# A change to a kernel

A Trainium2 kernel in raw Bass. Each change is traced through the code before it is run; then its result is given, and at the end why.

## The inputs

From the reference program:

~~~python
kernel_name = 'mk_dlrm_tower_d1_rec_r8_3c10ce'
~~~

The reference program's inputs, by name, type and shape:

~~~text
dense_ctx: float32 [2048, 16]
ids: int32 [2048, 39]
tbl_0: float32 [1000, 64]
tbl_1: float32 [12500, 64]
tbl_2: float32 [125000, 64]
tbl_3: float32 [12500, 64]
tbl_4: float32 [1000, 64]
tbl_5: float32 [1250, 64]
tbl_6: float32 [1250, 64]
tbl_7: float32 [125000, 64]
tbl_8: float32 [1250, 64]
tbl_9: float32 [12500, 64]
tbl_10: float32 [125000, 64]
tbl_11: float32 [1000, 64]
tbl_12: float32 [12500, 64]
tbl_13: float32 [12500, 64]
tbl_14: float32 [12500, 64]
tbl_15: float32 [1000, 64]
tbl_16: float32 [1250, 64]
tbl_17: float32 [1000, 64]
tbl_18: float32 [1000, 64]
tbl_19: float32 [12500, 64]
tbl_20: float32 [1000, 64]
tbl_21: float32 [1000, 64]
tbl_22: float32 [12500, 64]
tbl_23: float32 [1000, 64]
tbl_24: float32 [1000, 64]
tbl_25: float32 [1250, 64]
tbl_26: float32 [1000, 64]
tbl_27: float32 [1250, 64]
tbl_28: float32 [1000, 64]
tbl_29: float32 [1250, 64]
tbl_30: float32 [1000, 64]
tbl_31: float32 [1000, 64]
tbl_32: float32 [1000, 64]
tbl_33: float32 [1000, 64]
tbl_34: float32 [1250, 64]
tbl_35: float32 [1000, 64]
tbl_36: float32 [1000, 64]
tbl_37: float32 [1000, 64]
tbl_38: float32 [1000, 64]
W_top1: float32 [757, 512]
b_top1: float32 [512]
W_top2: float32 [512, 256]
b_top2: float32 [256]
W_top3: float32 [256, 1]
~~~

## The kernel

This version passes the check below. Lines that stand in the diff are not repeated here, as marked.

~~~python
import concourse.bass as bass
from concourse import mybir
from contextlib import ExitStack
VOCABS = [1000, 12500, 125000, 12500, 1000, 1250, 1250, 125000, 1250, 12500, 125000, 1000, 12500,
          12500, 12500, 1000, 1250, 1000, 1000, 12500, 1000, 1000, 12500, 1000, 1000, 1250, 1000,
          1250, 1000, 1250, 1000, 1000, 1000, 1000, 1250, 1000, 1000, 1000, 1000]
BATCH = 2048
DIM = 64
P = 128
NF = len(VOCABS)
NPAIR = NF * (NF - 1) // 2
NDENSE = 16
H1, H2 = 512, 256
R = 32
KINDS = [dict(vocab=1000, q=32, fpg=4), dict(vocab=1250, q=40, fpg=3)]
A_FIELDS = [f for f, v in enumerate(VOCABS) if v == 1000]
B_FIELDS = [f for f, v in enumerate(VOCABS) if v == 1250]
SMALL = A_FIELDS + B_FIELDS
NS = len(SMALL)
GROUPS = []
for fields, kind in ((A_FIELDS, KINDS[0]), (B_FIELDS, KINDS[1])):
    for first in range(0, len(fields), kind["fpg"]):
        n = min(kind["fpg"], len(fields) - first)
        GROUPS.append((kind["q"], n, len(fields) * 0 + first + (0 if kind is KINDS[0] else len(A_FIELDS)),
                       n * kind["q"]))
NG = len(GROUPS)
NGA = sum(g[0] == 32 for g in GROUPS)
MEDIUM = [f for f, v in enumerate(VOCABS) if v == 12500]
MR, MQ = 100, 125
DENSE_MEDIUM = MEDIUM[:1]
GATHERED = MEDIUM[1:] + [f for f, v in enumerate(VOCABS) if v == 125000]
NGAT = len(GATHERED)
ORDER = SMALL + DENSE_MEDIUM + GATHERED
NL = NS + 1
POS = {f: i for i, f in enumerate(ORDER)}
TILES = BATCH // P
# ... lines 37 to 48 stand in the diff
          c_field, c_part, c_pow2, c_onehot, c_select, c_ident, y_out):
    fp32, bf16, fp16, i32 = mybir.dt.float32, mybir.dt.bfloat16, mybir.dt.float16, mybir.dt.int32
    u32 = mybir.dt.uint32
    ALU = mybir.AluOpType
    ACT = mybir.ActivationFunctionType
    AX = mybir.AxisListType
    ctx = ExitStack()
    with ctx:
        def sb(name, shape, dt):
            return ctx.enter_context(nc.sbuf_tensor(name, shape, dt))
        def sem(name):
            return ctx.enter_context(nc.semaphore(name))
        ids_s = sb("ids_s", [P, TILES, NF], i32)
        ids_f = sb("ids_f", [NL, BATCH], i32)
# ... lines 63 to 69 stand in the diff
        mrows = sb("mrows", [MQ, MR * DIM], fp32)
        sums = sb("sums", [P, NG * R + MR], fp32)
# ... lines 72 to 87 stand in the diff
        s_parts = sb("s_parts", [SK, CHUNK], bf16)
        rowv = sb("rowv", [P, 2, CHUNK], fp32)
        z = sb("z", [P, KC - 1, CHUNK], fp32)
        zlast = sb("zlast", [LAST_K, BATCH], fp32)
        w1_s = sb("w1_s", [P, KC, H1], fp32)
        w2_s = sb("w2_s", [P, H1 // P, H2], fp32)
        w3_s = sb("w3_s", [P, H2 // P], fp32)
        b1_s = sb("b1_s", [P, H1 // P], fp32)
        b2_s = sb("b2_s", [P, H2 // P], fp32)
        h1_s = sb("h1_s", [P, H1 // P, CHUNK], fp32)
# ... lines 98 to 105 stand in the diff
        ld_part = sem("ld_part")
        ld_pow2 = sem("ld_pow2")
        ld_onehot = sem("ld_onehot")
        ld_select = sem("ld_select")
        ld_ident = sem("ld_ident")
        ld_rows = [sem(f"ld_rows{g}") for g in range(NG)]
        ld_mrows = [sem(f"ld_mrows{i}") for i in range(2)]
        ld_w = sem("ld_w")
        ld_dense = sem("ld_dense")
        quot_clear = sem("quot_clear")
        sums_clear = sem("sums_clear")
        prep = sem("prep")
        quot_ready = sem("quot_ready")
        bcast_ready = sem("bcast_ready")
        hot_ready = sem("hot_ready")
        mhot_ready = sem("mhot_ready")
        blocks_ready = sem("blocks_ready")
        looked_mm = sem("looked_mm")
# ... lines 124 to 135 stand in the diff
        cut_b_ready = sem("cut_b_ready")
        parts_ready = sem("parts_ready")
        select_ready = sem("select_ready")
        rowv_ready = sem("rowv_ready")
        z_ready = sem("z_ready")
        h1_ready = sem("h1_ready")
        h1_relu = sem("h1_relu")
        h2_ready = sem("h2_ready")
        h2_relu = sem("h2_relu")
        y_ready = sem("y_ready")
        y_copied = sem("y_copied")
# ... lines 147 to 153 stand in the diff
        def _(sp):
            nc.sync.sem_inc(y_stored, 16)
            sp.dma_start(ids_f[:, :], ids_field).then_inc(ld_ids, 16)
# ... lines 157 to 172 stand in the diff
        def _(pool):
            pool.wait_ge(ld_ids_s, 16)
            with nc.gpsimd.Fori(0, CHUNKS // SLOTS) as it:
                for s in range(SLOTS):
                    pool.wait_ge(grows_used[s], it + 1)
                    nc.gpsimd.tensor_copy(
                        index[:, s, :, :], ids_s[:, bass.ds(it * (SLOTS * TPC) + s * TPC, TPC), NL:NF]
                    ).then_inc(index_ready, 1)
                    pool.wait_ge(index_ready, s + 1)
                    for t in range(TPC):
                        for j in range(NGAT):
                            nc.gpsimd.indirect_dma_start(
                                out=grows[:, s, t, j, :], out_offset=None, in_=gathered[j],
                                in_offset=bass.IndirectOffsetOnAxis(ap=index[:, s, t, j:j + 1].bitcast(u32), axis=0),
                            ).then_inc(gathered_in[s], 16)
                nc.gpsimd.sem_clear(index_ready)
# ... lines 189 to 240 stand in the diff
            def link(ins):
                chain[0] += 1
                ins.then_inc(prep, 1)
                dve.wait_ge(prep, chain[0])
# ... lines 245 to 376 stand in the diff
                        pe.wait_ge(hot_ready, b * NG + 1)
                    elif g >= 7:
                        pe.wait_ge(hot_ready, b * NG + g - 5)
                    nc.tensor.matmul(ps[0:used, g % 7, :], onehot_w[:, g, 0:used], quot[:, bass.ds(b * 512, 512)],
                                     start=True, stop=True).then_inc(bcast_ready, 1)
                pe.wait_ge(mhot_ready, b + 1)
                nc.tensor.matmul(ps[0:MQ, 7, :], onehot_w[:, NG, 0:MQ], quot[:, bass.ds(b * 512, 512)],
                                 start=True, stop=True).then_inc(bcast_ready, 1)
# ... lines 385 to 457 stand in the diff
    import concourse.bacc as bacc
    from concourse.bass_utils import run_bass_kernel_spmd
    f32 = np.float32
    arrays = {}
    ids = np.ascontiguousarray(inputs["ids"])[:, ORDER]
    arrays["ids_sample"] = np.ascontiguousarray(ids.reshape(TILES, P, NF).transpose(1, 0, 2))
    arrays["ids_field"] = np.ascontiguousarray(ids[:, :NL].T)
    def filled(f, rows):
        table = np.asarray(inputs[f"tbl_{f}"])
        return np.concatenate([table, table[:rows - table.shape[0]]]).reshape(-1, R * DIM)
    arrays["rows_a"] = np.concatenate([filled(f, 32 * R) for f in A_FIELDS]).reshape(NGA, P, R * DIM)
    arrays["rows_b"] = np.concatenate([filled(f, 40 * R) for f in B_FIELDS])
    arrays["medium"] = np.asarray(inputs[f"tbl_{DENSE_MEDIUM[0]}"]).reshape(MQ, MR * DIM)
    for j, f in enumerate(GATHERED):
        arrays[f"gathered_{j}"] = np.asarray(inputs[f"tbl_{f}"])
    arrays["dense_t"] = np.ascontiguousarray(np.asarray(inputs["dense_ctx"]).T)
    arrays["w1"] = np.asarray(inputs["W_top1"])
    arrays["b1"] = np.ascontiguousarray(np.asarray(inputs["b_top1"]).reshape(H1 // P, P).T)
    arrays["w2"] = np.asarray(inputs["W_top2"])
    arrays["b2"] = np.ascontiguousarray(np.asarray(inputs["b_top2"]).reshape(H2 // P, P).T)
    arrays["w3"] = np.ascontiguousarray(np.asarray(inputs["W_top3"]).reshape(H2 // P, P).T)
    c_field = np.zeros((NL, 2), f32)
    c_field[:, 0], c_field[:, 1] = (R - 1) / 2, 1 / R
    c_field[NS:, 0], c_field[NS:, 1] = (MR - 1) / 2, 1 / MR
    part = np.arange(P)
    c_part = np.zeros((P, 12), f32)
    c_part[:, 0] = part
    for k in range(4):
        c_part[:, 1 + k] = part // 32 == k
    for k in range(3):
# ... lines 488 to 501 stand in the diff
    for n, (i, j) in enumerate(zip(rows, cols)):
        c_select[:, POS[i], 0, n] = 1
        c_select[:, POS[j], 1, n] = 1
    arrays["c_field"], arrays["c_part"], arrays["c_pow2"], arrays["c_onehot"] = c_field, c_part, c_pow2, c_onehot
    arrays["c_select"] = c_select.reshape(SK, 2, KC * P).astype(ml_dtypes.bfloat16)
    arrays["c_ident"] = np.eye(P, dtype=f32)
    nc = bacc.Bacc("TRN2", target_bir_lowering=False, num_devices=1)
    ap = {n: nc.dram_tensor(n, a.shape, mybir.dt.from_np(a.dtype), kind="ExternalInput").ap() for n, a in arrays.items()}
    y = nc.dram_tensor("y_out", (1, BATCH), mybir.dt.float32, kind="ExternalOutput").ap()
    tower(nc, ap["ids_sample"], ap["ids_field"], ap["rows_a"], ap["rows_b"], ap["medium"],
          [ap[f"gathered_{j}"] for j in range(NGAT)], ap["dense_t"], ap["w1"], ap["b1"], ap["w2"], ap["b2"],
          ap["w3"], ap["c_field"], ap["c_part"], ap["c_pow2"], ap["c_onehot"], ap["c_select"], ap["c_ident"], y)
    r = run_bass_kernel_spmd(nc, [arrays], core_ids=[0])
    return r.results[0]["y_out"].reshape(BATCH, 1)
~~~

## The check

Each version is built for the chip and then run in the instruction-level simulator with its race detector on. The run must end, and the outputs must be finite and agree with the reference within bounds. A version can fail by a data race, a semaphore race, a deadlock, NaN or inf, wrong values, a read of memory that it has not written, or a refusal by the build. The simulator fills memory that was never written with NaN and refuses most reads of bytes that still belong to an earlier tile.

## Change 1, to the kernel above

~~~diff
--- before.py
+++ after.py
@@ -37,12 +37,13 @@
 CHUNK = 256
 TPC = CHUNK // P
 CHUNKS = BATCH // CHUNK
-SLOTS = 4
+SLOTS = 2
 RING = 4
 KC = (NPAIR + NDENSE + P - 1) // P
 LAST_PAIRS = NPAIR - (KC - 1) * P
 LAST_K = LAST_PAIRS + NDENSE
 PARTS = 3
+QK = 32 + NS
 SK = PARTS * NF
 ROUND = 12582912.0
 def tower(nc, ids_sample, ids_field, rows_a, rows_b, medium, gathered, dense_t, w1, b1, w2, b2, w3,
@@ -63,7 +64,7 @@
         field_c = sb("field_c", [NL, 2], fp32)
         part_c = sb("part_c", [P, 12], fp32)
         pow2 = sb("pow2", [P, 7], i32)
-        onehot_w = sb("onehot_w", [65, NG + 1, P], fp16)
+        onehot_w = sb("onehot_w", [QK, NG + 1, P], fp16)
         select_w = sb("select_w", [SK, 2, KC * P], bf16)
         ident = sb("ident", [P, P], fp32)
         rows = sb("rows", [P, RING, R * DIM], fp32)
@@ -72,16 +73,15 @@
         rest = sb("rest", [P, NG * R + MR], fp32)
         sum_parts = sb("sum_parts", [P, PARTS, NG * R + MR], bf16)
         blocks = sb("blocks", [P, PARTS, NG, P], bf16)
-        quot = sb("quot", [65, BATCH], fp16)
+        quot = sb("quot", [QK, BATCH], fp16)
         hot = sb("hot", [P, NG + 1, BATCH], bf16)
         mquot = sb("mquot", [P, 2, TILES], fp32)
         mlow = sb("mlow", [P, TILES], i32)
-        bits = sb("bits", [P, 2, 2, NS, 5], i32)
-        mbits = sb("mbits", [P, 2, 2, 7], i32)
-        looked = sb("looked", [P, TILES, NL], fp32)
+        bits = sb("bits", [P, NS, 5], i32)
+        mbits = sb("mbits", [P, 7], i32)
         index = sb("index", [P, SLOTS, TPC, NGAT], i32)
         grows = sb("grows", [P, SLOTS, TPC, NGAT, DIM], fp32)
-        s_all = sb("s_all", [P, TPC, PARTS, NF], fp32)
+        s_all = sb("s_all", [P, TPC, NF], fp32)
         cut_a = sb("cut_a", [SK, CHUNK], bf16)
         rest_a = sb("rest_a", [SK, CHUNK], fp32)
         cut_b = sb("cut_b", [SK, CHUNK], bf16)
@@ -98,8 +98,10 @@
         h2_s = sb("h2_s", [P, H2 // P, CHUNK], fp32)
         y_s = sb("y_s", [1, CHUNK], fp32)
         ps = ctx.enter_context(nc.psum_tensor("ps", [P, 8, 512], fp32))
-        X = [ps[:, 4 * s:4 * s + 4, :].rearrange("p (t b) n -> p t (b n)", t=2) for s in range(2)]
-        B_ROW, B_COL, B_SUM, B_H2 = 4, 5, 6, 7
+        X = ps[:, 0:2, :].rearrange("p b n -> p (b n)")
+        B_H1, B_ROW, B_COL, B_SUM, B_H2 = 2, 4, 5, 6, 7
+        def h1_ps(m):
+            return ps[:, B_H1 + m // 2, m % 2 * CHUNK:(m % 2 + 1) * CHUNK]
         ld_ids = sem("ld_ids")
         ld_ids_s = sem("ld_ids_s")
         ld_field = sem("ld_field")
@@ -124,12 +126,12 @@
         bits_ready = sem("bits_ready")
         small_step = sem("small_step")
         medium_step = sem("medium_step")
-        looked_ready = [sem(f"looked_ready{u}") for u in range(2)]
+        picked = sem("picked")
         index_ready = sem("index_ready")
         gathered_in = [sem(f"gathered_in{s}") for s in range(SLOTS)]
         grows_used = [sem(f"grows_used{s}") for s in range(SLOTS)]
         rows_used = sem("rows_used")
-        s_ready = sem("s_ready")
+        sums_in = sem("sums_in")
         st_ready = sem("st_ready")
         cut_a_ready = sem("cut_a_ready")
         rest_a_ready = sem("rest_a_ready")
@@ -147,7 +149,7 @@
         y_stored = sem("y_stored")
         NW = 7
         QB = BATCH // 512
-        PAIRS = TILES // 2
+        M1, M2 = H1 // P, H2 // P
         NZ = (KC + 1) // 2
         block = ctx.enter_context(nc.Block())
         @block.sync
@@ -157,16 +159,33 @@
             sp.dma_start(field_c[:, :], c_field).then_inc(ld_field, 16)
             sp.dma_start(onehot_w[:, :, :], c_onehot).then_inc(ld_onehot, 16)
             sp.dma_start(part_c[:, :], c_part).then_inc(ld_part, 16)
-            for g, (q, n, first, used) in enumerate(GROUPS):
-                src = rows_a[g, :, :] if q == 32 else rows_b[(first - len(A_FIELDS)) * q:(first - len(A_FIELDS) + n) * q, :]
+            def load_group(g):
+                q, n, first, used = GROUPS[g]
+                at = (first - len(A_FIELDS)) * q
+                src = rows_a[g, :, :] if g < NGA else rows_b[at:at + used, :]
                 if g >= RING:
                     sp.wait_ge(rows_used, g - RING + 1)
                 sp.dma_start(rows[0:used, g % RING, :], src).then_inc(ld_rows[g], 16)
+            for g in range(RING):
+                load_group(g)
             half = MR // 2 * DIM
             for i in range(2):
-                sp.dma_start(mrows[:, i * half:(i + 1) * half], medium[:, i * half:(i + 1) * half]).then_inc(ld_mrows[i], 16)
+                sp.dma_start(mrows[:, i * half:(i + 1) * half],
+                             medium[:, i * half:(i + 1) * half]).then_inc(ld_mrows[i], 16)
+            for g in range(RING, NG):
+                load_group(g)
+            sp.dma_start(ident[:, :], c_ident).then_inc(ld_ident, 16)
+            sp.dma_start(select_w[:, :, :], c_select).then_inc(ld_select, 16)
+            sp.dma_start(zlast[LAST_PAIRS:LAST_K, :], dense_t).then_inc(ld_w, 16)
+            sp.dma_start(b1_s[:, :], b1).then_inc(ld_w, 16)
+            sp.dma_start(b2_s[:, :], b2).then_inc(ld_w, 16)
+            sp.dma_start(w3_s[:, :], w3).then_inc(ld_w, 16)
+            sp.dma_start(w1_s[:, 0:KC - 1, :],
+                         w1[0:(KC - 1) * P, :].rearrange("(c p) n -> p c n", p=P)).then_inc(ld_w, 16)
+            sp.dma_start(w1_s[0:LAST_K, KC - 1, :], w1[(KC - 1) * P:NPAIR + NDENSE, :]).then_inc(ld_w, 16)
+            sp.dma_start(w2_s[:, :, :], w2.rearrange("(c p) n -> p c n", p=P)).then_inc(ld_w, 16)
             with nc.sync.Fori(0, CHUNKS) as c:
-                sp.wait_ge(y_copied, c + 2)
+                sp.wait_ge(y_copied, c + 1)
                 sp.dma_start(y_out[:, bass.ds(c * CHUNK, CHUNK)], y_s[:, :]).then_inc(y_stored, 16)
             sp.wait_ge(y_stored, 16 * CHUNKS + 16)
         @block.gpsimd
@@ -189,52 +208,52 @@
         @block.scalar
         def _(act):
             nc.scalar.sem_inc(hot_ready, 1)
-            nc.scalar.sem_inc(y_copied, 1)
             act.dma_start(ids_s[:, :, :], ids_sample).then_inc(ld_ids_s, 16)
             act.dma_start(pow2[:, :], c_pow2).then_inc(ld_pow2, 16)
-            act.dma_start(ident[:, :], c_ident).then_inc(ld_ident, 16)
-            act.dma_start(select_w[:, :, :], c_select).then_inc(ld_select, 16)
-            act.dma_start(w1_s[:, 0:KC - 1, :], w1[0:(KC - 1) * P, :].rearrange("(c p) n -> p c n", p=P)).then_inc(ld_w, 16)
-            act.dma_start(w1_s[0:LAST_K, KC - 1, :], w1[(KC - 1) * P:NPAIR + NDENSE, :]).then_inc(ld_w, 16)
-            act.dma_start(w2_s[:, :, :], w2.rearrange("(c p) n -> p c n", p=P)).then_inc(ld_w, 16)
-            act.dma_start(w3_s[:, :], w3).then_inc(ld_w, 16)
-            act.dma_start(b1_s[:, :], b1).then_inc(ld_w, 16)
-            act.dma_start(b2_s[:, :], b2).then_inc(ld_w, 16)
-            act.dma_start(zlast[LAST_PAIRS:LAST_K, :], dense_t).then_inc(ld_w, 16)
+            act.wait_ge(ld_part, 16)
             with nc.scalar.Fori(0, QB) as b:
                 for g, (q, n, first, used) in enumerate(GROUPS):
                     act.wait_ge(bcast_ready, b * (NG + 1) + g + 1)
-                    nc.scalar.activation(hot[0:used, g, bass.ds(b * 512, 512)], ps[0:used, g % 7, :],
-                                         ACT.Relu).then_inc(hot_ready, 1)
+                    nc.scalar.activation(hot[0:used, g, bass.ds(b * 512, 512)], ps[0:used, g % 7, :], ACT.Relu,
+                                         bias=part_c[0:used, 10:11] if g < NGA else part_c[0:used, 11:12]
+                                         ).then_inc(hot_ready, 1)
             act.wait_ge(ld_w, 16 * NW)
-            with nc.scalar.Fori(0, CHUNKS) as c:
-                act.wait_ge(st_ready, c + 2)
+            def cut(c):
+                act.wait_ge(st_ready, c + 1)
                 nc.scalar.activation(cut_a[:, :], ps[0:SK, B_SUM, 0:CHUNK], ACT.Copy).then_inc(cut_a_ready, 1)
                 act.wait_ge(rest_a_ready, c + 1)
                 nc.scalar.activation(cut_b[:, :], rest_a[:, :], ACT.Copy).then_inc(cut_b_ready, 1)
-                for k in range(NZ):
-                    act.wait_ge(select_ready, c * NZ + k + 1)
-                    if k > 0:
-                        act.wait_ge(z_ready, c * NZ + k)
-                    if k < NZ - 1:
-                        nc.scalar.activation(rowv[:, :, :], ps[:, B_ROW, :].rearrange("p (a n) -> p a n", a=2),
-                                             ACT.Copy).then_inc(rowv_ready, 2)
-                    else:
-                        nc.scalar.activation(rowv[:, 0, :], ps[:, B_ROW, 0:CHUNK], ACT.Copy).then_inc(rowv_ready, 1)
-                        nc.scalar.activation(rowv[0:LAST_PAIRS, 1, :], ps[0:LAST_PAIRS, B_ROW, CHUNK:],
-                                             ACT.Copy).then_inc(rowv_ready, 1)
-                for m in range(H1 // P):
-                    act.wait_ge(h1_ready, c * (H1 // P) + m + 1)
-                    nc.scalar.activation(h1_s[:, m, :], ps[:, m, 0:CHUNK], ACT.Relu,
-                                         bias=b1_s[:, m:m + 1]).then_inc(h1_relu, 1)
-                for m in range(H2 // P):
-                    act.wait_ge(h2_ready, c * (H2 // P) + m + 1)
-                    nc.scalar.activation(h2_s[:, m, :], ps[:, B_H2 if m == 0 else B_COL, 0:CHUNK], ACT.Relu,
+            def row_factor(c, k):
+                act.wait_ge(select_ready, c * NZ + k + 1)
+                if k < NZ - 1:
+                    nc.scalar.activation(rowv[:, :, :], ps[:, B_ROW, :].rearrange("p (a n) -> p a n", a=2),
+                                         ACT.Copy).then_inc(rowv_ready, 1)
+                else:
+                    nc.scalar.activation(rowv[:, 0, :], ps[:, B_ROW, 0:CHUNK], ACT.Copy)
+                    nc.scalar.activation(rowv[0:LAST_PAIRS, 1, :], ps[0:LAST_PAIRS, B_ROW, CHUNK:],
+                                         ACT.Copy).then_inc(rowv_ready, 1)
+            def layers(c, last):
+                row_factor(c, 1)
+                row_factor(c, 2)
+                for m in range(M1):
+                    act.wait_ge(h1_ready, c * M1 + m + 1)
+                    nc.scalar.activation(h1_s[:, m, :], h1_ps(m), ACT.Relu, bias=b1_s[:, m:m + 1]).then_inc(h1_relu, 1)
+                if not last:
+                    cut(c + 1)
+                for m in range(M2):
+                    act.wait_ge(h2_ready, c * M2 + m + 1)
+                    nc.scalar.activation(h2_s[:, m, :], ps[:, B_H2, m * CHUNK:(m + 1) * CHUNK], ACT.Relu,
                                          bias=b2_s[:, m:m + 1]).then_inc(h2_relu, 1)
+                if not last:
+                    row_factor(c + 1, 0)
                 act.wait_ge(y_ready, c + 1)
                 act.wait_ge(y_stored, (c + 1) * 16)
-                nc.scalar.activation(y_s[:, :], ps[0:1, B_ROW, 0:CHUNK],
-                                     ACT.Copy).then_inc(y_copied, 1)
+                nc.scalar.activation(y_s[:, :], ps[0:1, B_SUM, CHUNK:2 * CHUNK], ACT.Copy).then_inc(y_copied, 1)
+            cut(0)
+            row_factor(0, 0)
+            with nc.scalar.Fori(0, CHUNKS - 1) as c:
+                layers(c, False)
+            layers(CHUNKS - 1, True)
         @block.vector
         def _(dve):
             chain = [0]
@@ -245,132 +264,142 @@
             nc.vector.sem_inc(mhot_ready, 1)
             for s in range(SLOTS):
                 nc.vector.sem_inc(grows_used[s], 1)
-            for u in range(2):
-                nc.vector.sem_inc(looked_ready[u], 1)
             nc.vector.memset(quot[:, :].bitcast(fp32), 0.0).then_inc(quot_clear, 1)
             nc.vector.memset(sums[:, :], 0.0).then_inc(sums_clear, 1)
             dve.wait_ge(quot_clear, 1)
-            nc.vector.memset(quot[64:65, :], 1.0).then_inc(quot_ready, 1)
             dve.wait_ge(ld_ids, 16)
             dve.wait_ge(ld_field, 16)
             link(nc.vector.tensor_scalar(ids_f[:, :].bitcast(fp32), ids_f[:, :], field_c[:, 0:1], field_c[:, 1:2],
                                          ALU.subtract, ALU.mult))
             link(nc.vector.tensor_scalar(quot[0:NL, :], ids_f[:, :].bitcast(fp32), ROUND, ROUND, ALU.add, ALU.subtract))
             nc.vector.tensor_tensor(quot[32:32 + NS, :], quot[0:NS, :], quot[0:NS, :], ALU.mult).then_inc(quot_ready, 1)
+            dve.wait_ge(ld_part, 16)
+            def one_hot_medium(b):
+                dve.wait_ge(bcast_ready, (b + 1) * (NG + 1))
+                nc.vector.tensor_scalar(hot[0:MQ, NG, b * 512:(b + 1) * 512], ps[0:MQ, 7, :], part_c[0:MQ, 0:1],
+                                        None, ALU.is_equal).then_inc(mhot_ready, 1)
+            def sum_group(g):
+                used = GROUPS[g][3]
+                dve.wait_ge(ld_rows[g], 16)
+                nc.vector.tensor_reduce(sums[0:used, g * R:(g + 1) * R],
+                                        rows[0:used, g % RING, :].rearrange("p (r d) -> p r d", d=DIM), AX.X,
+                                        ALU.add).then_inc(rows_used, 1)
+            dve.wait_ge(sums_clear, 1)
+            for g in range(RING):
+                sum_group(g)
+                if g:
+                    one_hot_medium(g - 1)
             dve.wait_ge(ld_ids_s, 16)
             mid = ids_s[:, :, NS]
             link(nc.vector.tensor_scalar(mquot[:, 0, :], mid, (MR - 1) / 2, 1.0 / MR, ALU.subtract, ALU.mult))
             link(nc.vector.tensor_scalar(mquot[:, 1, :], mquot[:, 0, :], ROUND, ROUND, ALU.add, ALU.subtract))
             link(nc.vector.scalar_tensor_tensor(out=mlow[:, :], in0=mquot[:, 1, :], scalar=-float(MR), in1=mid,
                                                 op0=ALU.mult, op1=ALU.add))
-            dve.wait_ge(ld_part, 16)
-            def one_hot_medium(b):
-                dve.wait_ge(bcast_ready, (b + 1) * (NG + 1))
-                nc.vector.tensor_scalar(hot[0:MQ, NG, b * 512:(b + 1) * 512], ps[0:MQ, 7, :], part_c[0:MQ, 0:1],
-                                        None, ALU.is_equal).then_inc(mhot_ready, 1)
-            dve.wait_ge(sums_clear, 1)
-            for g, (q, n, first, used) in enumerate(GROUPS):
-                dve.wait_ge(ld_rows[g], 16)
-                ins = nc.vector.tensor_reduce(sums[0:used, g * R:(g + 1) * R],
-                                              rows[0:used, g % RING, :].rearrange("p (r d) -> p r d", d=DIM), AX.X, ALU.add).then_inc(rows_used, 1)
-                if g % 2:
-                    one_hot_medium(g // 2)
             for i in range(2):
                 dve.wait_ge(ld_mrows[i], 16)
                 h = MR // 2
-                ins = nc.vector.tensor_reduce(
+                nc.vector.tensor_reduce(
                     sums[0:MQ, NG * R + i * h:NG * R + (i + 1) * h],
-                    mrows[:, i * h * DIM:(i + 1) * h * DIM].rearrange("p (r d) -> p r d", d=DIM), AX.X, ALU.add)
-            link(ins)
+                    mrows[:, i * h * DIM:(i + 1) * h * DIM].rearrange("p (r d) -> p r d", d=DIM), AX.X,
+                    ALU.add)
+            for g in range(RING, NG):
+                sum_group(g)
+                if g == RING:
+                    one_hot_medium(3)
+            dve.wait_ge(rows_used, NG)
             link(nc.vector.tensor_copy(sum_parts[:, 0, :], sums[:, :]))
             link(nc.vector.tensor_tensor(rest[:, :], sums[:, :], sum_parts[:, 0, :], ALU.subtract))
             link(nc.vector.tensor_copy(sum_parts[:, 1, :], rest[:, :]))
             link(nc.vector.tensor_tensor(sum_parts[:, 2, :], rest[:, :], sum_parts[:, 1, :], ALU.subtract))
             small = sum_parts[:, :, 0:NG * R].rearrange("p a (g r) -> p a g r", r=R)
             for f in range(4):
-                ins = nc.vector.tensor_scalar(blocks[:, :, 0:NGA, f * R:(f + 1) * R], small[:, :, 0:NGA, :],
-                                              part_c[:, 1 + f:2 + f], None, ALU.mult)
+                nc.vector.tensor_scalar(blocks[:, :, 0:NGA, f * R:(f + 1) * R], small[:, :, 0:NGA, :],
+                                        part_c[:, 1 + f:2 + f], None, ALU.mult)
             for f in range(3):
                 ins = nc.vector.tensor_scalar(blocks[:, :, NGA:NG, f * R:(f + 1) * R], small[:, :, NGA:NG, :],
                                               part_c[:, 5 + f:6 + f], None, ALU.mult)
             ins.then_inc(blocks_ready, 1)
             dve.wait_ge(ld_pow2, 16)
-            with nc.vector.Fori(0, PAIRS // 2) as i:
-                for u in range(2):
-                    nc.vector.tensor_tensor(
-                        bits[:, u, :, :, :],
-                        ids_s[:, bass.ds(i * 4 + 2 * u, 2), 0:NS].unsqueeze(3).broadcast_to([P, 2, NS, 5]),
-                        pow2[:, 0:5].unsqueeze(1).unsqueeze(1).broadcast_to([P, 2, NS, 5]),
-                        ALU.bitwise_and).then_inc(bits_ready, 1)
-                    dve.wait_ge(looked_mm, i * 2 + u + 1)
-                    nc.vector.tensor_tensor(
-                        mbits[:, u, :, :],
-                        mlow[:, bass.ds(i * 4 + 2 * u, 2)].unsqueeze(2).broadcast_to([P, 2, 7]),
-                        pow2[:, :].unsqueeze(1).broadcast_to([P, 2, 7]),
-                        ALU.bitwise_and).then_inc(bits_ready, 1)
-                    dve.wait_ge(bits_ready, 2 * u + 2)
-                    x = X[u][:, :, 0:NS * R].rearrange("p t (f r) -> p t f r", r=R)
-                    xm = X[u][:, :, NS * R:NS * R + MR]
-                    for step in range(7):
-                        k = 64 >> step
-                        n = min(k, MR - k)
+            x_small = X[:, 0:NS * R].rearrange("p (f r) -> p f r", r=R)
+            x_mid = X[:, NS * R:NS * R + MR]
+            def pick(c, t):
+                tile = c * TPC + t
+                nc.vector.tensor_tensor(
+                    bits[:, :, :], ids_s[:, bass.ds(tile, 1), 0:NS].rearrange("p t f -> p (t f)").unsqueeze(2).broadcast_to([P, NS, 5]),
+                    pow2[:, 0:5].unsqueeze(1).broadcast_to([P, NS, 5]), ALU.bitwise_and).then_inc(bits_ready, 1)
+                dve.wait_ge(looked_mm, tile + 1)
+                nc.vector.tensor_tensor(mbits[:, :], mlow[:, bass.ds(tile, 1)].broadcast_to([P, 7]), pow2[:, :],
+                                        ALU.bitwise_and).then_inc(bits_ready, 1)
+                dve.wait_ge(bits_ready, 2)
+                for step in range(7):
+                    k = 64 >> step
+                    n = min(k, MR - k)
+                    if step > 0:
+                        dve.wait_ge(medium_step, step)
+                    nc.vector.copy_predicated(x_mid[:, 0:n], mbits[:, 6 - step:7 - step].broadcast_to([P, n]),
+                                              x_mid[:, k:k + n]).then_inc(medium_step, 1)
+                    if step < 5:
+                        k = 16 >> step
                         if step > 0:
-                            dve.wait_ge(medium_step, u * 7 + step)
+                            dve.wait_ge(small_step, step)
                         nc.vector.copy_predicated(
-                            xm[:, :, 0:n], mbits[:, u, :, 6 - step:7 - step].broadcast_to([P, 2, n]),
-                            xm[:, :, k:k + n]).then_inc(medium_step, 1)
-                        if step < 5:
-                            k = 16 >> step
-                            if step > 0:
-                                dve.wait_ge(small_step, u * 5 + step)
-                            nc.vector.copy_predicated(
-                                x[:, :, :, 0:k], bits[:, u, :, :, 4 - step:5 - step].broadcast_to([P, 2, NS, k]),
-                                x[:, :, :, k:2 * k]).then_inc(small_step, 1)
-                    dve.wait_ge(small_step, u * 5 + 5)
-                    nc.vector.tensor_copy(looked[:, bass.ds(i * 4 + 2 * u, 2), 0:NS],
-                                          x[:, :, :, 0]).then_inc(looked_ready[u], 1)
-                    dve.wait_ge(medium_step, u * 7 + 7)
-                    nc.vector.tensor_copy(looked[:, bass.ds(i * 4 + 2 * u, 2), NS:NL],
-                                          xm[:, :, 0:1]).then_inc(looked_ready[u], 1)
+                            x_small[:, :, 0:k], bits[:, :, 4 - step:5 - step].broadcast_to([P, NS, k]),
+                            x_small[:, :, k:2 * k]).then_inc(small_step, 1)
+                dve.wait_ge(small_step, 5)
+                nc.vector.tensor_copy(s_all[:, t, 0:NS], x_small[:, :, 0])
+                dve.wait_ge(medium_step, 7)
+                nc.vector.tensor_copy(s_all[:, t, NS:NL], x_mid[:, 0:1]).then_inc(picked, 1)
                 for step_sem in (bits_ready, small_step, medium_step):
                     nc.vector.sem_clear(step_sem)
-            for u in range(2):
-                dve.wait_ge(looked_ready[u], PAIRS + 1)
-            with nc.vector.Fori(0, CHUNKS // SLOTS) as it:
+            def sum_gathered(s, it):
+                dve.wait_ge(gathered_in[s], (it + 1) * (16 * TPC * NGAT))
+                nc.vector.tensor_reduce(s_all[:, :, NL:NF], grows[:, s, :, :, :], AX.X,
+                                        ALU.add).then_inc(sums_in, 1)
+                dve.wait_ge(sums_in, it * SLOTS + s + 1)
+                nc.vector.sem_inc(grows_used[s], 1)
+            def cut(c):
+                dve.wait_ge(cut_a_ready, c + 1)
+                nc.vector.scalar_tensor_tensor(out=rest_a[:, :], in0=cut_a[:, :], scalar=part_c[0:SK, 8:9],
+                                               in1=ps[0:SK, B_SUM, 0:CHUNK], op0=ALU.mult,
+                                               op1=ALU.add).then_inc(rest_a_ready, 1)
+                dve.wait_ge(cut_b_ready, c + 1)
+                nc.vector.scalar_tensor_tensor(out=s_parts[:, :], in0=cut_b[:, :], scalar=part_c[0:SK, 9:10],
+                                               in1=rest_a[:, :], op0=ALU.mult, op1=ALU.add).then_inc(parts_ready, 1)
+            def products(c, k):
+                dve.wait_ge(rowv_ready, c * NZ + k + 1)
+                if k < NZ - 1:
+                    nc.vector.tensor_tensor(z[:, 2 * k:2 * k + 2, :], rowv[:, :, :],
+                                            ps[:, B_COL, :].rearrange("p (a n) -> p a n", a=2),
+                                            ALU.mult).then_inc(z_ready, 1)
+                else:
+                    nc.vector.tensor_tensor(z[:, 2 * k, :], rowv[:, 0, :], ps[:, B_COL, 0:CHUNK], ALU.mult)
+                    nc.vector.tensor_tensor(zlast[0:LAST_PAIRS, bass.ds(c * CHUNK, CHUNK)], rowv[0:LAST_PAIRS, 1, :],
+                                            ps[0:LAST_PAIRS, B_COL, CHUNK:], ALU.mult).then_inc(z_ready, 1)
+            def step(c, s_next, it_next):
+                products(c, 1)
+                if s_next is not None:
+                    pick(c + 1, 0)
+                products(c, 2)
+                if s_next is not None:
+                    pick(c + 1, 1)
+                    sum_gathered(s_next, it_next)
+                    cut(c + 1)
+                    products(c + 1, 0)
+            pick(0, 0)
+            pick(0, 1)
+            sum_gathered(0, 0)
+            cut(0)
+            dve.wait_ge(ld_w, 16 * NW)
+            products(0, 0)
+            with nc.vector.Fori(0, CHUNKS // SLOTS - 1) as it:
                 for s in range(SLOTS):
-                    c = it * SLOTS + s
-                    dve.wait_ge(gathered_in[s], (it + 1) * (16 * TPC * NGAT))
-                    dve.wait_ge(st_ready, c + 1)
-                    nc.vector.tensor_reduce(s_all[:, :, 0, NL:NF], grows[:, s, :, :, :], AX.X, ALU.add).then_inc(grows_used[s], 1)
-                    ins = nc.vector.tensor_copy(s_all[:, :, 0, 0:NL], looked[:, bass.ds(it * (SLOTS * TPC) + s * TPC, TPC), :])
-                    ins.then_inc(s_ready, 1)
-                    dve.wait_ge(s_ready, c * 3 + 1)
-                    dve.wait_ge(grows_used[s], it + 2)
-                    for a in (1, 2):
-                        nc.vector.tensor_copy(s_all[:, :, a, :], s_all[:, :, 0, :]).then_inc(s_ready, 1)
-                    dve.wait_ge(cut_a_ready, c + 1)
-                    nc.vector.scalar_tensor_tensor(out=rest_a[:, :], in0=cut_a[:, :], scalar=part_c[0:SK, 8:9],
-                                                   in1=ps[0:SK, B_SUM, 0:CHUNK], op0=ALU.mult,
-                                                   op1=ALU.add).then_inc(rest_a_ready, 1)
-                    dve.wait_ge(cut_b_ready, c + 1)
-                    nc.vector.scalar_tensor_tensor(out=s_parts[:, :], in0=cut_b[:, :], scalar=part_c[0:SK, 9:10],
-                                                   in1=rest_a[:, :], op0=ALU.mult, op1=ALU.add).then_inc(parts_ready, 1)
-                    for k in range(NZ):
-                        dve.wait_ge(rowv_ready, (c * NZ + k + 1) * 2)
-                        if k < NZ - 1:
-                            nc.vector.tensor_tensor(z[:, 2 * k:2 * k + 2, :], rowv[:, :, :],
-                                                    ps[:, B_COL, :].rearrange("p (a n) -> p a n", a=2),
-                                                    ALU.mult).then_inc(z_ready, 1)
-                        else:
-                            nc.vector.tensor_tensor(z[:, 2 * k, :], rowv[:, 0, :], ps[:, B_COL, 0:CHUNK], ALU.mult)
-                            nc.vector.tensor_tensor(zlast[0:LAST_PAIRS, bass.ds(c * CHUNK, CHUNK)],
-                                                    rowv[0:LAST_PAIRS, 1, :], ps[0:LAST_PAIRS, B_COL, CHUNK:],
-                                                    ALU.mult).then_inc(z_ready, 1)
+                    step(it * SLOTS + s, (s + 1) % SLOTS, it + (s + 1) // SLOTS)
+            step(CHUNKS - 2, SLOTS - 1, CHUNKS // SLOTS - 1)
+            step(CHUNKS - 1, None, None)
         @block.tensor
         def _(pe):
-            nc.tensor.sem_inc(st_ready, 1)
             pe.wait_ge(ld_onehot, 16)
-            pe.wait_ge(quot_ready, 2)
+            pe.wait_ge(quot_ready, 1)
             with nc.tensor.Fori(0, QB) as b:
                 for g, (q, n, first, used) in enumerate(GROUPS):
                     if g == 0:
@@ -385,73 +414,91 @@
             pe.wait_ge(blocks_ready, 1)
             pe.wait_ge(hot_ready, QB * NG + 1)
             pe.wait_ge(mhot_ready, QB + 1)
-            with nc.tensor.Fori(0, PAIRS // 2) as i:
-                for u in range(2):
-                    pe.wait_ge(looked_ready[u], i * 2 + 1)
-                    for t in range(2):
-                        at = i * (4 * P) + (2 * u + t) * P
-                        for g, (q, n, first, used) in enumerate(GROUPS):
-                            for a in range(PARTS):
-                                nc.tensor.matmul(X[u][:, t, first * R:(first + n) * R],
-                                                 hot[0:used, g, bass.ds(at, P)], blocks[0:used, a, g, 0:n * R],
-                                                 start=a == 0, stop=a == PARTS - 1)
-                        for a in range(PARTS):
-                            ins = nc.tensor.matmul(X[u][:, t, NS * R:NS * R + MR], hot[0:MQ, NG, bass.ds(at, P)],
-                                                   sum_parts[0:MQ, a, NG * R:], start=a == 0, stop=a == PARTS - 1)
-                    ins.then_inc(looked_mm, 1)
-            for u in range(2):
-                pe.wait_ge(looked_ready[u], PAIRS + 1)
-            pe.wait_ge(ld_ident, 16)
-            pe.wait_ge(ld_select, 16)
-            pe.wait_ge(ld_w, 16 * NW)
-            with nc.tensor.Fori(0, CHUNKS) as c:
-                pe.wait_ge(s_ready, (c + 1) * 3)
+            def look_up(c, t):
+                tile = c * TPC + t
+                at = tile * P
+                for g, (q, n, first, used) in enumerate(GROUPS):
+                    for a in range(PARTS):
+                        nc.tensor.matmul(X[:, first * R:(first + n) * R], hot[0:used, g, bass.ds(at, P)],
+                                         blocks[0:used, a, g, 0:n * R], start=a == 0, stop=a == PARTS - 1)
+                for a in range(PARTS):
+                    ins = nc.tensor.matmul(X[:, NS * R:NS * R + MR], hot[0:MQ, NG, bass.ds(at, P)],
+                                           sum_parts[0:MQ, a, NG * R:], start=a == 0, stop=a == PARTS - 1)
+                ins.then_inc(looked_mm, 1)
+            def transpose_sums(c):
+                pe.wait_ge(picked, (c + 1) * TPC)
+                pe.wait_ge(sums_in, c + 1)
                 for t in range(TPC):
                     ins = nc.tensor.matmul(ps[0:SK, B_SUM, t * P:(t + 1) * P],
-                                           s_all[:, t, :, :].rearrange("p a f -> p (a f)"), ident[:, :],
+                                           s_all[:, t, :].unsqueeze(1).broadcast_to([P, PARTS, NF]), ident[:, :],
                                            start=True, stop=True)
                 ins.then_inc(st_ready, 1)
-                pe.wait_ge(parts_ready, c + 1)
-                def select(k):
-                    if k == 0:
-                        pe.wait_ge(y_copied, c + 1)
-                    else:
-                        pe.wait_ge(z_ready, c * NZ + k)
-                    for side, bank in ((0, B_ROW), (1, B_COL)):
-                        for a in range(2):
-                            kc = 2 * k + a
-                            m = P if kc < KC - 1 else LAST_PAIRS
-                            ins = nc.tensor.matmul(ps[0:m, bank, a * CHUNK:(a + 1) * CHUNK],
-                                                   select_w[:, side, kc * P:kc * P + m], s_parts[:, :],
-                                                   start=True, stop=True)
-                    ins.then_inc(select_ready, 1)
-                select(0)
-                for k in range(NZ):
-                    if k + 1 < NZ:
-                        select(k + 1)
-                    pe.wait_ge(z_ready, c * NZ + k + 1)
+            def select(c, k):
+                if k == 0:
+                    pe.wait_ge(parts_ready, c + 1)
+                else:
+                    pe.wait_ge(z_ready, c * NZ + k)
+                for side, bank in ((0, B_ROW), (1, B_COL)):
                     for a in range(2):
                         kc = 2 * k + a
-                        for m in range(H1 // P):
-                            if kc < KC - 1:
-                                ins = nc.tensor.matmul(ps[:, m, 0:CHUNK], w1_s[:, kc, m * P:(m + 1) * P], z[:, kc, :],
-                                                       start=kc == 0, stop=False)
-                            else:
-                                nc.tensor.matmul(ps[:, m, 0:CHUNK], w1_s[0:LAST_K, kc, m * P:(m + 1) * P],
-                                                 zlast[:, bass.ds(c * CHUNK, CHUNK)],
-                                                 start=False, stop=True).then_inc(h1_ready, 1)
-                for m in range(H2 // P):
-                    for k in range(H1 // P):
+                        m = P if kc < KC - 1 else LAST_PAIRS
+                        ins = nc.tensor.matmul(ps[0:m, bank, a * CHUNK:(a + 1) * CHUNK],
+                                               select_w[:, side, kc * P:kc * P + m], s_parts[:, :],
+                                               start=True, stop=True)
+                ins.then_inc(select_ready, 1)
+            def layer1(c, k):
+                pe.wait_ge(z_ready, c * NZ + k + 1)
+                for kc in (2 * k, 2 * k + 1):
+                    for m in range(M1):
+                        if kc < KC - 1:
+                            nc.tensor.matmul(h1_ps(m), w1_s[:, kc, m * P:(m + 1) * P], z[:, kc, :],
+                                             start=kc == 0 and m % 2 == 0, stop=False, skip_group_check=True)
+                        else:
+                            nc.tensor.matmul(h1_ps(m), w1_s[0:LAST_K, kc, m * P:(m + 1) * P],
+                                             zlast[:, bass.ds(c * CHUNK, CHUNK)], start=False, stop=True,
+                                             skip_group_check=True).then_inc(h1_ready, 1)
+            def layer2(c):
+                for m in range(M2):
+                    for k in range(M1):
                         if m == 0:
-                            pe.wait_ge(h1_relu, c * (H1 // P) + k + 1)
-                        ins = nc.tensor.matmul(ps[:, B_H2 if m == 0 else B_COL, 0:CHUNK], w2_s[:, k, m * P:(m + 1) * P],
-                                               h1_s[:, k, :], start=k == 0, stop=k == H1 // P - 1)
+                            pe.wait_ge(h1_relu, c * M1 + k + 1)
+                        ins = nc.tensor.matmul(ps[:, B_H2, m * CHUNK:(m + 1) * CHUNK], w2_s[:, k, m * P:(m + 1) * P],
+                                               h1_s[:, k, :], start=k == 0, stop=k == M1 - 1)
                     ins.then_inc(h2_ready, 1)
-                for k in range(H2 // P):
-                    pe.wait_ge(h2_relu, c * (H2 // P) + k + 1)
-                    ins = nc.tensor.matmul(ps[0:1, B_ROW, 0:CHUNK], w3_s[:, k:k + 1], h2_s[:, k, :],
-                                           start=k == 0, stop=k == H2 // P - 1)
+            def layer3(c):
+                for k in range(M2):
+                    pe.wait_ge(h2_relu, c * M2 + k + 1)
+                    ins = nc.tensor.matmul(ps[0:1, B_SUM, CHUNK:2 * CHUNK], w3_s[:, k:k + 1], h2_s[:, k, :],
+                                           start=k == 0, stop=k == M2 - 1)
                 ins.then_inc(y_ready, 1)
+            def step(c, last):
+                select(c, 1)
+                layer1(c, 0)
+                if not last:
+                    look_up(c + 1, 0)
+                select(c, 2)
+                layer1(c, 1)
+                if not last:
+                    pe.wait_ge(picked, (c + 1) * TPC + 1)
+                    look_up(c + 1, 1)
+                layer1(c, 2)
+                if not last:
+                    transpose_sums(c + 1)
+                layer2(c)
+                if not last:
+                    select(c + 1, 0)
+                layer3(c)
+            look_up(0, 0)
+            pe.wait_ge(picked, 1)
+            look_up(0, 1)
+            pe.wait_ge(ld_ident, 16)
+            transpose_sums(0)
+            pe.wait_ge(ld_select, 16)
+            select(0, 0)
+            pe.wait_ge(ld_w, 16 * NW)
+            with nc.tensor.Fori(0, CHUNKS - 1) as c:
+                step(c, False)
+            step(CHUNKS - 1, True)
 def kernel(**inputs):
     import numpy as np
     import ml_dtypes
@@ -488,14 +535,15 @@
         c_part[:, 5 + k] = part // 40 == k
     c_part[:, 8] = -1.0 * (part >= NF)
     c_part[:, 9] = -1.0 * (part >= 2 * NF)
+    c_part[:, 10] = 1 - (part % 32) ** 2
+    c_part[:, 11] = 1 - (part % 40) ** 2
     c_pow2 = np.tile(2 ** np.arange(7, dtype=np.int32), (P, 1)).astype(np.int32)
-    c_onehot = np.zeros((65, NG + 1, P), np.float16)
+    c_onehot = np.zeros((QK, NG + 1, P), np.float16)
     for g, (q, n, first, used) in enumerate(GROUPS):
         for p in range(used):
             h = p % q
             c_onehot[first + p // q, g, p] = 2 * h
             c_onehot[32 + first + p // q, g, p] = -1
-            c_onehot[64, g, p] = 1 - h * h
     c_onehot[NS, NG, :] = 1
     c_select = np.zeros((PARTS, NF, 2, KC * P), f32)
     rows, cols = np.triu_indices(NF, k=1)
~~~

### Trace

1. The diff, hunk by hunk.
- Constants: `SLOTS` 4 to 2, new `QK`.
- Buffers: `onehot_w` and `quot` have `QK` rows, `bits`/`mbits` serve one tile, `looked` is gone, `s_all` is [P, TPC, NF].
- PSUM: `X` is banks 0-1, h1 is packed two per bank in 2-3, rows/columns/sums/h2 use 4/5/6/7, and y is the upper half of 6.
- Semaphores: `picked` and `sums_in` are new. `looked_ready`, `s_ready` and the initial increments of `st_ready` and `y_copied` go.
- SP: loads reordered, weights moved here, `y_copied` wait is `c + 1`.
- ACT: the one-hot bias comes from `part_c`, and `cut`, `row_factor`, `layers` are staggered.
- DVE: sums reordered, per-tile `pick`, staggered `step`.
- PE: lookup merged into the chunk loop, h1 and h2 share banks.
- Host: `c_part` columns 10 and 11, `c_onehot` without row 64.

2. Sizes. The lists give 20 A fields and 8 B fields, so NS=28, NL=29, NGAT=10, NGA=5, NG=8, QK=60. NPAIR=741, KC=6, NZ=3, LAST_PAIRS=101, LAST_K=117, SK=117. CHUNKS=8. SBUF shrinks: `grows` alone drops from 20480 to 10240 bytes per partition. No space question.

3. One-hot arithmetic. Is the removed ones row replaced? PSUM holds 2hq - q², the bias adds `1 - (part % 32) ** 2` or `% 40`, giving 1-(q-h)², and Relu leaves the one-hot. `act.wait_ge(ld_part, 16)` precedes it. Rows 29..31 of `quot` are zero from the memset, and rows 32..59 are the squares. `quot_ready` now gets one increment and PE waits for 1. Closed.

4. Loads and early sums. SP issues groups 0..3, mrows, then 4..7 waiting for `rows_used` 1..4. DVE sums 0..3 without needing 4..7, so no cycle. `one_hot_medium` runs for b = 0, 1, 2 after groups 1, 2, 3 and for b = 3 after group 4. PE at b=3 needs `mhot_ready` 4 = initial 1 + 3. `dve.wait_ge(rows_used, NG)` is met at 8. The mrows reduces carry no increment, but precede sums 4..7, and the Trainium skill gives VectorE a strict FIFO queue, so the wait follows them. `ld_w` gets seven DMAs, NW=7. Closed.

5. Lookup in `X`. Columns reach 896+100=996 of 1024. A groups end at 512 and 640, so no matmul crosses a bank. Each three-matmul group finishes before the next `start`. Before `look_up(c+1, 0)`, `transpose_sums(c)` has waited `picked >= 2c+2`. Before `look_up(c+1, 1)` stands `picked >= 2c+3`, met by `pick(c+1, 0)`. For `pick`: bits reach 2, medium 7, small 5, all waited before the clears. `copy_predicated` has one PSUM data input, the mask being in SBUF, and ranges such as 0:36 from 64:100 are disjoint.

6. Gathering. c=0 uses slot 0, it 0; loop trip it=0, s=0 takes slot 1, it 0; s=1 takes slot 0, it 1, waiting 640 = 2*320. The middle trip it=1, s=1 waits `sums_in` 2*2+1 = 5, chunk 4. The last is slot 1, it 3: 1280 and `sums_in` 8. `grows_used` rises after the `sums_in` wait, so Pool cannot overwrite early. Closed.

7. `s_all` is single. Can `pick(c+1, 0)` overwrite it under the transpose of c? DVE has passed `cut(c)`, which waits `cut_a_ready`, which follows `st_ready` c+1. Closed.

8. Removed `z_ready` wait of ACT on `rowv`. `select(c, k)` waits `z_ready` c*3+k, and ACT waits `select_ready`; for k=0, `layer1(c-1, 2)` has waited 3c. Ordered. `s_parts` is rewritten after `products(c, 2)`, which follows `select(c, 2)` through ACT. `z` is rewritten only after `select(c+1, 0)`, behind all of layer 1 on PE, whose matmuls complete in order.

9. Cycle check for c=0: PE select 1, layer1 0, look_up, select 2 (needs products 1), layer1 1, waits picked 3 (DVE pick after products 1), look_up, layer1 2 (needs products 2), transpose, layer2. ACT: rows 1 and 2, h1, cut, h2, row 0, y. Each need has an earlier supplier. `y_copied` 1 meets SP's first wait, `y_stored` 16 meets ACT's, and at c=7 they are 8 and 128. No deadlock.

10. Bank 6. y sits beside the transpose. `layer3(c)` follows `select(c+1, 0)`, which waits `parts_ready` c+2, so ACT and DVE reads of sums are over. The y read of c precedes ACT's row factors of c+1, and `transpose_sums(c+2)` follows `z_ready` 3c+6, hence follows that read. Ordered.

11. Banks 2 and 3. Accumulation bits: `start=kc == 0 and m % 2 == 0` clears the bank once, and m=1 then finds clear bits and overwrites. Values are right. Does anything keep ACT off the bank while PE writes? At kc=5 PE issues m=0, `.then_inc(h1_ready, 1)`, then m=1 into `h1_ps(1)`, also bank 2, with no wait between. ACT waits `h1_ready, c * M1 + m + 1`, which is 1 for c=0, m=0, and reads `h1_ps(0)`, bank 2 columns 0:256. PE's m=1 write to columns 256:512 on the same partitions is unordered with that read. The same holds for m=2 and m=3 in bank 3. The Trainium skill's PSUM page says a TensorE write and a ScalarE read in one bank and quadrant at the same time collide even at disjoint columns.

12. Bank 7. `layer2` increments `h2_ready` after m=0, then writes `ps[:, B_H2, 256:512]`, while ACT, released at `h2_ready` c*2+1, reads `ps[:, B_H2, 0:256]`. PE waits for h2_relu only in `layer3`. The same unordered pair. The replaced lines used separate banks, `ps[:, m, 0:CHUNK]` and `B_H2 if m == 0 else B_COL`, so this access is new.

13. Remaining operands. The transpose's stationary `broadcast_to([P, PARTS, NF])` names 117 columns in the order `a, f` as before. The rearrange of `ids_s[:, bass.ds(tile, 1), 0:NS]` merges a dimension of size 1, and whether the builder takes it is not shown.

14. Weighing. Counts, slots, accumulation bits and waits close. What remains is the bank sharing of step 11, met first in chunk 0 between PE's m=1 final matmul and ACT's m=0 read, then step 12. The bytes are disjoint, so only a bank-level check reports it; the check names PSUM bank conflicts. Forecast: a PSUM bank conflict on bank 2, with a pass possible if only bytes are compared.

Verdict before the run: it fails with a data race (chance of passing: 42 in 100).

### Result

The version was refused by the build.

~~~text
AssertionError: matmul: the stationary operand (lhsT) lowers to [[78, 128], [0, 3], [1, 39]], which must be a [K, M] pattern with exactly one free dimension (got 3 dims including the partition dim); slice or rearrange lhsT so its free dims merge (the compiler back end: "RHS AP can only have one free dimension")
  line 559, in kernel: tower(nc, ap["ids_sample"], ap["ids_field"], ap["rows_a"], ap["rows_b"], ap["medium"],
  line 399, in tower: @block.tensor
  line 495, in _: transpose_sums(0)
  line 432, in transpose_sums: ins = nc.tensor.matmul(ps[0:SK, B_SUM, t * P:(t + 1) * P],
~~~

## Trying a fix

The message says that the stationary operand of the transpose lowers to `[[78, 128], [0, 3], [1, 39]]`, three dims where one partition dim and one free dim are allowed. The change shrank `s_all` to `[P, TPC, NF]`, so a partition's row is 2 * 39 = 78 elements, and passed `s_all[:, t, :].unsqueeze(1).broadcast_to([P, PARTS, NF])`. The step of 0 over 3 parts cannot merge with the step of 1 over 39 fields. Step 13 counted the 117 columns, not the dims. A repair that keeps one matmul for all 117 output partitions has to supply 117 stored columns. Three matmuls would start outputs at partitions 39 and 78, which are no column tile positions. So `s_all` regains its part dimension and VectorE writes all three copies directly. No other printed stationary operand has two free dims.

~~~diff
--- before.py
+++ after.py
@@ -82,5 +82,5 @@
         index = sb("index", [P, SLOTS, TPC, NGAT], i32)
         grows = sb("grows", [P, SLOTS, TPC, NGAT, DIM], fp32)
-        s_all = sb("s_all", [P, TPC, NF], fp32)
+        s_all = sb("s_all", [P, TPC, PARTS, NF], fp32)
         cut_a = sb("cut_a", [SK, CHUNK], bf16)
         rest_a = sb("rest_a", [SK, CHUNK], fp32)
@@ -347,13 +347,15 @@
                             x_small[:, :, k:2 * k]).then_inc(small_step, 1)
                 dve.wait_ge(small_step, 5)
-                nc.vector.tensor_copy(s_all[:, t, 0:NS], x_small[:, :, 0])
+                nc.vector.tensor_copy(s_all[:, t, :, 0:NS],
+                                      x_small[:, :, 0].unsqueeze(1).broadcast_to([P, PARTS, NS]))
                 dve.wait_ge(medium_step, 7)
-                nc.vector.tensor_copy(s_all[:, t, NS:NL], x_mid[:, 0:1]).then_inc(picked, 1)
+                nc.vector.tensor_copy(s_all[:, t, :, NS], x_mid[:, 0:1].broadcast_to([P, PARTS])).then_inc(picked, 1)
                 for step_sem in (bits_ready, small_step, medium_step):
                     nc.vector.sem_clear(step_sem)
             def sum_gathered(s, it):
                 dve.wait_ge(gathered_in[s], (it + 1) * (16 * TPC * NGAT))
-                nc.vector.tensor_reduce(s_all[:, :, NL:NF], grows[:, s, :, :, :], AX.X,
-                                        ALU.add).then_inc(sums_in, 1)
+                for a in range(PARTS):
+                    ins = nc.vector.tensor_reduce(s_all[:, :, a, NL:NF], grows[:, s, :, :, :], AX.X, ALU.add)
+                ins.then_inc(sums_in, 1)
                 dve.wait_ge(sums_in, it * SLOTS + s + 1)
                 nc.vector.sem_inc(grows_used[s], 1)
@@ -431,5 +433,5 @@
                 for t in range(TPC):
                     ins = nc.tensor.matmul(ps[0:SK, B_SUM, t * P:(t + 1) * P],
-                                           s_all[:, t, :].unsqueeze(1).broadcast_to([P, PARTS, NF]), ident[:, :],
+                                           s_all[:, t, :, :].rearrange("p a f -> p (a f)"), ident[:, :],
                                            start=True, stop=True)
                 ins.then_inc(st_ready, 1)
~~~

Parts and fields now merge into one free dim of 117, as before the change. `s_all` grows from 312 to 936 bytes per partition, well inside what `grows` freed. `sums_in` still rises once per chunk, on the last of three reduces, so every count holds. The new risks are the broadcast reads of PSUM and the rest of the tensor block, not yet built. The bank sharing of steps 11 and 12 remains and may now show as a race. Chance of passing: 60 in 100.

The patched version failed with a data race.

~~~text
PsumBankConflict: PSUM bank conflict (core 0): Activation READ(ps) and the earlier PE WRITE(ps) both use PSUM bank 2, partitions 0-31, and nothing orders them: the earlier instruction is PE instruction #180 and engine Activation is only synchronized with PE instructions through #179. Two engines may not access one 2048-byte PSUM bank within the same 32-partition quadrant at the same time, reads included and whether or not their bytes overlap (here partitions 0-127 on PE and 0-127 on Activation): the bank is one single-ported RAM per partition and the hardware does not arbitrate. On trn2 the NEFF runs to completion and NRT reports TRAINIUM_NC_ERROR_TYPE_PSUM_COLLISION (NRT_EXEC_COMPLETED_WITH_ERR, code 1004), a colliding read can return corrupted data and a colliding Activation or DVE write is mostly dropped; measured for every pairing of a PE write, an Activation read or write and a DVE read or write in one block, clean across quadrants and across banks. Order the two with a semaphore wait, or put them on different banks. (neuron-cc's scheduler fences such pairs, in a pass concourse 
~~~

### A second try, on top of the first

The operand refusal is gone; the fault it hid now shows, the one named in step 11. The message, cut at its end, pairs a PE write, instruction #180, with an Activation read in bank 2 while Activation is synchronized only through #179. Change 1 packs `h1_ps(0)` and `h1_ps(1)` into bank 2. At `kc` 5 the m=0 matmul raises `h1_ready` to 1, which releases the m=0 Relu, and the m=1 matmul still writes the same bank. Bank 3 has the slip for m=2 and 3, bank 7 for `h2_ready` (step 12). A repair must make each read wait for the last write to its bank. Raising two waits of ACT keeps the packing; separate banks would undo it, and a PE wait between matmuls would add a handshake.

~~~diff
--- before.py
+++ after.py
@@ -237,10 +237,10 @@
                 row_factor(c, 2)
                 for m in range(M1):
-                    act.wait_ge(h1_ready, c * M1 + m + 1)
+                    act.wait_ge(h1_ready, c * M1 + m // 2 * 2 + 2)
                     nc.scalar.activation(h1_s[:, m, :], h1_ps(m), ACT.Relu, bias=b1_s[:, m:m + 1]).then_inc(h1_relu, 1)
                 if not last:
                     cut(c + 1)
                 for m in range(M2):
-                    act.wait_ge(h2_ready, c * M2 + m + 1)
+                    act.wait_ge(h2_ready, c * M2 + M2)
                     nc.scalar.activation(h2_s[:, m, :], ps[:, B_H2, m * CHUNK:(m + 1) * CHUNK], ACT.Relu,
                                          bias=b2_s[:, m:m + 1]).then_inc(h2_relu, 1)
~~~

The Relus of m=0 and 1 now wait for count 2 of the chunk, those of m=2 and 3 for 4, and both h2 reads for 2, so PE has finished each bank. PE waits for nothing from ACT between those matmuls, so no cycle arises. The next writes follow `h1_relu` and `h2_relu`. Bank 6 closes by step 10. The risk left is a later fault or wrong value, as the run stopped in the first layers. Chance of passing: 77 in 100.

The patched version passed the check.

The run confirms both repairs together in the simulator; the patched version was not run on a chip. The raised `h2_ready` wait was never tested alone. The patch cures both faults. It gives up the smaller `s_all`, reads `grows` three times, and drops ACT's overlap with the bank's second write. Try 2's "A repair must make each read wait" is too strong: its message also allows "put them on different banks".

## Why change 1 failed

The deciding rule is the build's, in the first message: in a matmul without a `perf_mode`, as here, the free dimensions of the stationary operand have to merge into one, so, with both counts above 1, the outer step has to equal the inner step times the inner count. Here 0 is not 1 times 39. Before the change, copies stored by `for a in (1, 2)` met it.

The second message gives the second rule: accesses by two engines to one bank and quadrant, reads included, need an order, even over disjoint bytes. One bank per `m` met it.

On a chip. The build refuses this version, so no program exists and nothing reaches a chip.

The trace in hindsight. Step 13 went wrong. It visited the operand but closed it because the stationary's `broadcast_to([P, PARTS, NF])` "names 117 columns in the order `a, f` as before". Column order was checked; the lowered steps were not. The removed loop `for a in (1, 2)` and the old `rearrange` also showed that the copies had been stored in memory, where the matmul read them as one flat run.

Step 10 is also wrong in a detail: `row_factor(c + 1, 0)` comes before the y read of c in ACT order. Only factors 1 and 2 follow it. Its closure stands, since `z_ready` 3c+6 needs factor 2.

Step 11 named a real race, which the first try's run reported, but not the first failure: the build stopped earlier. Step 12 describes the same hazard in bank 7, and no run reported that pair. Step 14's "the check names PSUM bank conflicts" does not match the printed list, which has data races but no bank conflict. The run shows that the race detector reports one all the same. Its "What remains is the bank sharing of step 11" is false too, since the stationary operand was still open.

To carry over. When a change rewrites a matmul's stationary operand, for instance with a stride-0 broadcast in place of stored copies, write out its [step, count] pairs and check that the free dimensions merge into one.
